# A change to a kernel

A Trainium2 kernel in raw Bass. Each change is traced through the code before it is run; then its result is given, and at the end why.

## The inputs

From the reference program:

~~~python
kernel_name = 'mk_flamingo_gated_d1_seqx_r4_3ad7b4'
~~~

The reference program's inputs, by name, type and shape:

~~~text
x: float32 [32, 100, 256]
ctx_1024: float32 [32, 361, 256]
mask_BxSxS2_bf1: bool [32, 100, 361]
g_xattn: float32 [1]
g_ffn: float32 [1]
L0_xattn_Wq: float32 [256, 256]
L0_xattn_bq: float32 [256]
L0_xattn_Wk: float32 [256, 256]
L0_xattn_bk: float32 [256]
L0_xattn_Wv: float32 [256, 256]
L0_xattn_bv: float32 [256]
L0_xattn_Wo: float32 [256, 256]
L0_xattn_bo: float32 [256]
L0_ffn_q_w: float32 [1024, 256]
L0_ffn_k_w: float32 [1024, 256]
L0_ffn_v_w: float32 [64, 256, 128]
L0_ffn_o_w: float32 [64, 128, 256]
L0_ffn_sel_v_w: float32 [64, 256]
L0_ffn_sel_o_w: float32 [64, 256]
L0_ffn_route_scale: float32 [1]
~~~

## The kernel

This version passes the check below. Parts that the changes do not touch are left out, as marked.

~~~python
from contextlib import ExitStack
import concourse.bass as bass
from concourse import mybir
F32 = mybir.dt.float32
F16 = mybir.dt.float16
U8 = mybir.dt.uint8
ALU = mybir.AluOpType
ACT = mybir.ActivationFunctionType
AX = mybir.AxisListType.X
NB, SQ, SK, D = 32, 100, 361, 256
T = NB * SQ
P = 128
NT = T // P
DC = D // P
XH, XD = 16, 16
XG = P // XD
KC = 3
KW = -(-SK // KC)
SKP = KC * KW
KL = SK - (KC - 1) * KW
H, E, PD = 8, 8, 128
HE = H * E
WS = 64.0
EPS = 1e-5
BIG = 3.4028234663852886e38
NW = 400
NC = T // NW
V_BANK = (2, 0, 1)
def at_least(eng, sem, value):
    if not isinstance(value, int) or value > 0:
        eng.wait_ge(sem, value)
def pass_wait(eng, passed):
    eng.sem_inc(passed, 1)
class Batch:
    def __init__(self, n, par, half):
        self.n, self.par, self.half = n, par, half
    def next(self):
        return Batch(self.n + 1, 1 - self.par, self.half + self.par)
    def before(self):
        return Batch(self.n - 1, 1 - self.par, self.half - (1 - self.par))
def fixed(n):
    return Batch(n, n % 2, n // 2)
def batches(eng, body):
    body(fixed(0))
    body(fixed(1))
    with eng.Fori(1, NB // 2 - 1) as i:
        body(Batch(2 * i, 0, i))
        body(Batch(2 * i + 1, 1, i))
    body(fixed(NB - 2))
    body(fixed(NB - 1))
def is_first(b):
    return isinstance(b.n, int) and b.n == 0
def is_last(b):
    return isinstance(b.n, int) and b.n == NB - 1
class Store:
    def __init__(self, nc, ctx):
        self.nc, self.ctx = nc, ctx
    def sbuf(self, name, shape, dt=F32):
        return self.ctx.enter_context(self.nc.sbuf_tensor(name, shape, dt))
    def psum(self, name, shape):
        return self.ctx.enter_context(self.nc.psum_tensor(name, shape, F32))
    def sem(self, name):
        return self.ctx.enter_context(self.nc.semaphore(name))
    def sems(self, name, n):
        return [self.sem(f"{name}_{i}") for i in range(n)]
def rstd_steps(dve, mv, std, rstd, half, s_step, s_std, base):
    var = mv[:, :, 1]
    dve.tensor_scalar(var, var, EPS, None, ALU.add).then_inc(s_step, 1)
# ... lines 69 to 85 left out
def stage_queries(nc, k, x, g_xattn, g_ffn, wq_t, bq, q_parts):
    with ExitStack() as ctx:
# ... lines 88 to 95 left out
        std, rstd, half = (m.sbuf(n, [P, NT]) for n in ("q_std", "q_rstd", "q_half"))
# ... lines 97 to 105 left out
        s_xn, s_t, s_xnt, s_q, s_hi, s_lo, s_out = (
            m.sem(f"q_s_{n}") for n in ("xn", "t", "xnt", "q", "hi", "lo", "out"))
        with nc.Block() as block:
            @block.sync
            def _(sp):
                for i in range(5):
                    sp.dma_start(xt[:, 5 * i:5 * i + 5, :],
                                 x[640 * i:640 * i + 640, :].rearrange("(t p) d -> p t d", p=P)
                                 ).then_inc(s_x[i], 16)
                sp.dma_start(wq[:, :, :], wq_t.rearrange("(c p) e -> p c e", p=P)).then_inc(s_w, 16)
                sp.dma_start(bqc[:, :], bq).then_inc(s_w, 16)
                for i, g in enumerate((g_xattn, g_ffn)):
                    sp.dma_start(k.tanh_g[:, i:i + 1], g.partition_broadcast(P)).then_inc(s_g, 16)
                for g in range(2):
                    cut = slice(g * T // 2, (g + 1) * T // 2)
                    sp.wait_ge(s_hi, DC * NC // 2 * (g + 1))
                    sp.dma_start(q_parts[0, :, cut].rearrange("(c p) t -> p c t", p=P),
                                 qhi[:, :, cut]).then_inc(s_out, 16)
                    sp.wait_ge(s_lo, DC * NC // 2 * (g + 1))
                    sp.dma_start(q_parts[1, :, cut].rearrange("(c p) t -> p c t", p=P),
                                 qlo[:, :, cut]).then_inc(s_out, 16)
                sp.wait_ge(s_out, 64)
            @block.gpsimd
            def _(pool):
                pool.memset(k.ident[:, :], 0.0).then_inc(s_id, 1)
                pool.wait_ge(s_id, 1)
                pool.affine_select(out=k.ident[:, :], in_=k.ident[:, :], compare_op=ALU.not_equal,
                                   fill=1.0, base=0, pattern=[[-1, P]],
                                   channel_multiplier=1).then_inc(s_id, 1)
            @block.vector
            def _(dve):
                for t in range(NT):
                    if t % 5 == 0:
                        dve.wait_ge(s_x[t // 5], 16)
                    dve.bn_stats(st[:, t, :], xt[:, t, :]).then_inc(s_st, 1)
                dve.wait_ge(s_st, NT)
                for t in range(NT):
                    dve.bn_aggr(mv[:, t, :], st[:, t, :]).then_inc(s_mv, 1)
                dve.wait_ge(s_mv, NT)
                rstd_steps(dve, mv, std, rstd, half, s_step, s_std, 0)
                def normalize(t, par):
                    at_least(dve, s_t, t - 1)
                    dve.tensor_scalar(xn[:, par, :], xt[:, t, :], mv[:, t, 0:1], rstd[:, t:t + 1],
                                      ALU.subtract, ALU.mult).then_inc(s_xn, 1)
                for t in range(NT):
                    normalize(t, t % 2)
                dve.wait_ge(s_w, 32)
                for n in range(DC * NC):
                    c, w = n % DC, n // DC
                    dve.wait_ge(s_hi, n + 1)
                    dve.scalar_tensor_tensor(
                        out=qlo[:, c, w * NW:(w + 1) * NW], in0=pq[:, n % 4, 0:NW],
                        scalar=bqc[:, c:c + 1], in1=qhi[:, c, w * NW:(w + 1) * NW],
                        op0=ALU.add, op1=ALU.subtract).then_inc(s_lo, 1)
            @block.scalar
            def _(act):
                act.wait_ge(s_g, 32)
                act.activation(k.tanh_g[:, :], k.tanh_g[:, :], ACT.Tanh).then_inc(s_tanh, 1)
                act.wait_ge(s_step, 1)
                act.activation(std[:, :], mv[:, :, 1], ACT.Sqrt).then_inc(s_std, 1)
                for t in range(NT):
                    act.wait_ge(s_t, t + 1)
                    act.activation(xnt[:, :, t * P:(t + 1) * P],
                                   pt[:, t % 2, 0:DC * P].rearrange("p (c n) -> p c n", c=DC),
                                   ACT.Copy).then_inc(s_xnt, 1)
                act.wait_ge(s_w, 32)
                for n in range(DC * NC):
                    c, w = n % DC, n // DC
                    act.wait_ge(s_q, n + 1)
                    act.activation(qhi[:, c, w * NW:(w + 1) * NW], pq[:, n % 4, 0:NW],
                                   ACT.Identity, bias=bqc[:, c:c + 1]).then_inc(s_hi, 1)
            @block.tensor
            def _(pe):
                pe.wait_ge(s_id, 2)
                for t in range(NT):
                    pe.wait_ge(s_xn, t + 1)
                    at_least(pe, s_xnt, t - 1)
                    for c in range(DC):
                        last = pe.transpose(pt[:, t % 2, c * P:(c + 1) * P],
                                            xn[:, t % 2, c * P:(c + 1) * P], k.ident[:, :])
                    last.then_inc(s_t, 1)
                pe.wait_ge(s_w, 32)
                pe.wait_ge(s_xnt, NT)
                for n in range(DC * NC):
                    c, w = n % DC, n // DC
                    at_least(pe, s_lo, n - 3)
                    for kc in range(DC):
                        last = pe.matmul(pq[:, n % 4, 0:NW], wq[:, kc, c * P:(c + 1) * P],
                                         xnt[:, kc, w * NW:(w + 1) * NW],
                                         start=kc == 0, stop=kc == DC - 1)
                    last.then_inc(s_q, 1)
def stage_cross(nc, k, x, ctx_t, mask, wk_t, bk, wv_t, bv, wo_t, bo, q_parts, k_parts, x1):
    with ExitStack() as ctx:
        m = Store(nc, ctx)
        wk, wv, wo = (m.sbuf(f"c_{n}", [P, DC, D]) for n in ("wk", "wv", "wo"))
        bkc, bvc = m.sbuf("c_bk", [P, DC]), m.sbuf("c_bv", [P, DC])
        bor = m.sbuf("c_bo", [1, D])
        ones = m.sbuf("c_ones", [P, P])
        bvb = m.sbuf("c_bvb", [P, DC, P])
        tgbo = m.sbuf("c_tgbo", [P, D])
        ctxb = m.sbuf("c_ctx", [P, 2, DC, SK])
# ... lines 207 to 214 left out
        x1b = m.sbuf("c_x1", [SQ, 2, D])
        sm = m.sbuf("c_sm", [SQ, 4, SK])
        nmax = m.sbuf("c_nmax", [SQ, 4])
        ex = m.sbuf("c_ex", [SQ, 4, SKP])
        ext = m.sbuf("c_ext", [KW, 4, KC * SQ])
# ... lines 220 to 222 left out
        rt = m.sbuf("c_rt", [P, DC * SQ])
        an = m.sbuf("c_an", [P, DC * SQ])
        p_s = m.psum("c_ps", [P, 2, 512])
        p_t = m.psum("c_pt", [P, 2, 512])
        p_a = m.psum("c_pa", [P, 512])
        p_p = m.psum("c_pp", [P, 3, 512])
        s_w, s_one, s_zero, s_bvb, s_bo, s_tg = (m.sem(f"c_s_{n}") for n in ("w", "one", "zero", "bvb", "bo", "tg"))
        s_ctx, s_kw, s_kst, s_qst, s_mask, s_x, s_st = (
            m.sems(f"c_s_{n}", 2) for n in ("ctx", "kw", "kst", "qst", "mask", "x", "st"))
        s_k, s_khi, s_klo, s_v, s_vz, s_mb, s_xb = (
            m.sem(f"c_s_{n}") for n in ("k", "khi", "klo", "v", "vz", "mb", "xb"))
        s_s, s_sm, s_ex, s_t, s_ext, s_pv = (m.sem(f"c_s_{n}") for n in ("s", "sm", "ex", "tr", "ext", "pv"))
        s_pass_dve, s_pass_pool, s_pass_sp = (m.sem(f"c_s_pass_{n}") for n in ("dve", "pool", "sp"))
        s_rd, s_rdx, s_r, s_rt, s_an, s_o, s_x1 = (
            m.sem(f"c_s_{n}") for n in ("rd", "rdx", "r", "rt", "an", "o", "x1"))
        with nc.Block() as block:
            @block.sync
            def _(sp):
                def load_ctx(b):
                    at_least(sp, s_v, KC * (b.n - 1))
                    sp.dma_start(ctxb[:, b.par, :, :],
                                 ctx_t[b.n, :, :].rearrange("(c p) s -> p c s", p=P)
                                 ).then_inc(s_ctx[b.par], 16)
                def load_queries(b):
                    at_least(sp, s_s, XH * (b.n - 1))
                    for ab in range(2):
                        for r in range(4):
                            row = 64 * ab + XD * r
                            src = q_parts[r // 2, :, bass.ds(b.n * SQ, SQ)].rearrange(
                                "(j a d) q -> a d j q", a=2, d=XD)
                            sp.dma_start(qst[row:row + XD, b.par, ab::2, :], src[ab]).then_inc(s_qst[b.par], 16)
                def load_rest(b):
                    at_least(sp, s_mb, b.n - 1)
                    pass_wait(sp, s_pass_sp)
                    sp.dma_start(mraw[:, b.par, :], mask[b.n, :, :]).then_inc(s_mask[b.par], 16)
                    at_least(sp, s_xb, b.n - 1)
                    sp.dma_start(xb[:, b.par, :], x[bass.ds(b.n * SQ, SQ), :]).then_inc(s_x[b.par], 16)
                def stack_keys(b):
                    for part, done, src in ((0, s_khi, khi), (1, s_klo, klo)):
                        sp.wait_ge(done, DC * (b.n + 1))
                        sp.dma_start(k_parts[b.par, part, :, :].rearrange("(c p) s -> p c s", p=P),
                                     src[:, b.par, :, :]).then_inc(s_kw[b.par], 16)
                    sp.wait_ge(s_kw[b.par], 32 * (b.half + 1))
                    at_least(sp, s_s, XH * (b.n - 1))
                    for ab in range(2):
                        for r in range(4):
                            row = 64 * ab + XD * r
                            src = k_parts[b.par, r % 2, :, :].rearrange("(j a d) s -> a d j s", a=2, d=XD)
                            sp.dma_start(kst[row:row + XD, b.par, :, :], src[ab]).then_inc(s_kst[b.par], 16)
                def store(b):
                    sp.wait_ge(s_x1, b.n + 1)
                    sp.dma_start(x1[bass.ds(b.n * SQ, SQ), :], x1b[:, b.par, :]).then_inc(s_st[b.par], 16)
                for dst, src in ((wk, wk_t), (wv, wv_t), (wo, wo_t)):
                    sp.dma_start(dst[:, :, :], src.rearrange("(c p) e -> p c e", p=P)).then_inc(s_w, 16)
                for dst, src in ((bkc, bk), (bvc, bv)):
                    sp.dma_start(dst[:, :], src).then_inc(s_w, 16)
                sp.dma_start(bor[:, :], bo.rearrange("(a n) -> a n", a=1)).then_inc(s_w, 16)
                load_ctx(fixed(0))
                load_ctx(fixed(1))
                load_rest(fixed(0))
                sp.wait_ge(s_zero, 1)
                load_queries(fixed(0))
                stack_keys(fixed(0))
                def body(b):
                    if not is_last(b):
                        n = b.next()
                        load_queries(n)
                        load_rest(n)
                        if not is_last(n):
                            load_ctx(n.next())
                        stack_keys(n)
                    if not is_first(b):
                        store(b.before())
                batches(sp, body)
                store(fixed(NB - 1))
                for par in range(2):
                    sp.wait_ge(s_st[par], 16 * NB // 2)
            @block.gpsimd
            def _(pool):
                pool.memset(qst[:, :, :, :], 0.0).then_inc(s_zero, 1)
                pool.memset(vz[:, :, :, :, :, :], 0.0).then_inc(s_zero, 1)
                pool.memset(ex[:, :, :], 0.0).then_inc(s_zero, 1)
                pool.wait_ge(s_tg, 1)
                def body(b):
                    pool.wait_ge(s_mask[b.par], 16 * (b.half + 1))
                    at_least(pool, s_sm, XH * (b.n - 1))
                    pass_wait(pool, s_pass_pool)
                    pool.tensor_scalar(mbias[:, b.par, :], mraw[:, b.par, :], BIG, -BIG,
                                       ALU.mult, ALU.add).then_inc(s_mb, 1)
                    pool.wait_ge(s_x[b.par], 16 * (b.half + 1))
                    at_least(pool, s_x1, b.n - 1)
                    pool.tensor_tensor(xbias[:, b.par, :], xb[:, b.par, :], tgbo[0:SQ, :],
                                       ALU.add).then_inc(s_xb, 1)
                batches(pool, body)
            @block.vector
            def _(dve):
                dve.memset(ones[:, :], 1.0).then_inc(s_one, 1)
                dve.wait_ge(s_w, 96)
                dve.wait_ge(s_one, 1)
                for c in range(DC):
                    dve.tensor_scalar(bvb[:, c, :], ones[:, :], bvc[:, c:c + 1], None,
                                      ALU.mult).then_inc(s_bvb, 1)
                dve.wait_ge(s_bo, 1)
                dve.tensor_scalar(tgbo[:, :], p_p[:, 2, 0:D], k.tanh_g[:, 0:1], None,
                                  ALU.mult).then_inc(s_tg, 1)
                def key_lo(b, c):
                    dve.wait_ge(s_khi, DC * b.n + c + 1)
                    at_least(dve, s_kw[b.par], 32 * b.half)
                    dve.scalar_tensor_tensor(out=klo[:, b.par, c, :], in0=p_p[:, c, 0:SK],
                                             scalar=bkc[:, c:c + 1], in1=khi[:, b.par, c, :],
                                             op0=ALU.add, op1=ALU.subtract).then_inc(s_klo, 1)
                def masked(b, h):
                    if h == 0:
                        dve.wait_ge(s_mb, b.n + 1)
                    dve.wait_ge(s_s, XH * b.n + h + 1)
                    at_least(dve, s_ex, XH * b.n + h - 3)
                    pass_wait(dve, s_pass_dve)
                    dve.tensor_tensor_reduce(
                        out=sm[:, h % 4, :], in0=p_s[0:SQ, h % 2, 0:SK], in1=mbias[:, b.par, :],
                        scale=-0.25, scalar=BIG, op0=ALU.add, op1=ALU.min,
                        accum_out=nmax[:, h % 4:h % 4 + 1]).then_inc(s_sm, 1)
                def copy_ext(b, h):
                    dve.wait_ge(s_t, XH * b.n + h + 1)
                    at_least(dve, s_pv, XH * b.n + h - 3)
                    dve.tensor_copy(ext[:, h % 4, :], p_t[0:KW, h % 2, 0:KC * SQ]).then_inc(s_ext, 1)
                def rden_spread(b):
                    dve.wait_ge(s_ex, XH * (b.n + 1))
                    dve.reciprocal(rden[:, :], den[:, b.par, :]).then_inc(s_rd, 1)
                    dve.wait_ge(s_rd, b.n + 1)
                    at_least(dve, s_r, b.n)
                    dve.tensor_copy(rdx[:, :, :], rden[:, :].unsqueeze(2).broadcast_to([SQ, XH, XD])
                                    ).then_inc(s_rdx, 1)
                def normalize(b):
                    dve.wait_ge(s_pv, XH * (b.n + 1))
                    dve.wait_ge(s_rt, b.n + 1)
                    at_least(dve, s_o, b.n)
                    dve.tensor_tensor(an[:, :], p_a[:, 0:DC * SQ], rt[:, :], ALU.mult).then_inc(s_an, 1)
                def residual(b):
                    dve.wait_ge(s_o, b.n + 1)
                    dve.wait_ge(s_xb, b.n + 1)
                    at_least(dve, s_st[b.par], 16 * b.half)
                    dve.scalar_tensor_tensor(out=x1b[:, b.par, :], in0=p_p[0:SQ, 2, 0:D],
                                             scalar=k.tanh_g[0:SQ, 0:1], in1=xbias[:, b.par, :],
                                             op0=ALU.mult, op1=ALU.add).then_inc(s_x1, 1)
                key_lo(fixed(0), 0)
                key_lo(fixed(0), 1)
                def body(b):
                    for i in range(XH + 4):
                        if i >= 4:
                            copy_ext(b, i - 4)
                        if i < XH:
                            masked(b, i)
                        if i in (1, 2) and not is_last(b):
                            key_lo(b.next(), i - 1)
                        if i == 4 and not is_first(b):
                            residual(b.before())
                        if i == XH + 1:
                            rden_spread(b)
                    normalize(b)
                batches(dve, body)
                residual(fixed(NB - 1))
            @block.scalar
            def _(act):
                def key_hi(b, c):
                    act.wait_ge(s_k, DC * b.n + c + 1)
                    at_least(act, s_kw[b.par], 32 * b.half)
                    act.activation(khi[:, b.par, c, :], p_p[:, c, 0:SK], ACT.Identity,
                                   bias=bkc[:, c:c + 1]).then_inc(s_khi, 1)
                def values(b, c):
                    if c == 0:
                        at_least(act, s_pv, XH * (b.n - 1))
                    act.wait_ge(s_v, KC * b.n + c + 1)
                    rows = KW if c < KC - 1 else KL
                    act.activation(vz[0:rows, b.par, c, :, 0:3:2, :],
                                   p_p[0:rows, V_BANK[c], 0:D].rearrange("p (j a d) -> p j a d", a=2, d=XD),
                                   ACT.Copy).then_inc(s_vz, 1)
                def exp(b, h):
                    if h == 0:
                        at_least(act, s_rd, b.n - 1)
                    act.wait_ge(s_sm, XH * b.n + h + 1)
                    at_least(act, s_t, XH * b.n + h - 3)
                    act.activation(ex[:, h % 4, 0:SK], sm[:, h % 4, :], ACT.Exp, scale=-1.0,
                                   bias=nmax[:, h % 4:h % 4 + 1],
                                   accum_out=den[:, b.par, h:h + 1]).then_inc(s_ex, 1)
                def copy_rt(b):
                    act.wait_ge(s_r, b.n + 1)
                    at_least(act, s_an, b.n)
                    act.activation(rt[:, :], p_p[:, 2, 0:DC * SQ], ACT.Copy).then_inc(s_rt, 1)
                act.wait_ge(s_zero, 3)
                key_hi(fixed(0), 0)
                key_hi(fixed(0), 1)
                for c in range(KC):
                    values(fixed(0), c)
                def body(b):
                    for i in range(XH + 3):
                        if i in (1, 2) and not is_last(b):
                            key_hi(b.next(), i - 1)
                        if i < XH:
                            exp(b, i)
                        if i == 5 and not is_last(b):
                            values(b.next(), 0)
                    if not is_last(b):
                        values(b.next(), 1)
                        values(b.next(), 2)
                    copy_rt(b)
                batches(act, body)
            @block.tensor
            def _(pe):
                def keys(b, c):
                    if c == 0:
                        pe.wait_ge(s_ctx[b.par], 16 * (b.half + 1))
                    at_least(pe, s_vz, KC * b.n - 1 + c)
                    for kc in range(DC):
                        last = pe.matmul(p_p[:, c, 0:SK], wk[:, kc, c * P:(c + 1) * P],
                                         ctxb[:, b.par, kc, :], start=kc == 0, stop=kc == DC - 1)
                    last.then_inc(s_k, 1)
                def values(b, c):
                    if c == 0:
                        at_least(pe, s_x1, b.n - 1)
                    else:
                        pe.wait_ge(s_klo, DC * b.n + c)
                    rows = KW if c < KC - 1 else KL
                    for kc in range(DC):
                        last = pe.matmul(p_p[0:rows, V_BANK[c], 0:D],
                                         ctxb[:, b.par, kc, c * KW:c * KW + rows], wv[:, kc, :],
                                         start=kc == 0, stop=kc == DC - 1)
                    last.then_inc(s_v, 1)
                def scores(b, h):
                    if h == 0:
                        pe.wait_ge(s_kst[b.par], 128 * (b.half + 1))
                        pe.wait_ge(s_qst[b.par], 128 * (b.half + 1))
                    at_least(pe, s_sm, XH * b.n + h - 1)
                    pe.matmul(p_s[0:SQ, h % 2, 0:SK], qst[:, b.par, h, :], kst[:, b.par, h // 2, :],
                              start=True, stop=True).then_inc(s_s, 1)
                def turn(b, h):
                    pe.wait_ge(s_ex, XH * b.n + h + 1)
                    at_least(pe, s_ext, XH * b.n + h - 1)
                    for c in range(KC):
                        last = pe.transpose(p_t[0:KW, h % 2, c * SQ:(c + 1) * SQ],
                                            ex[:, h % 4, c * KW:(c + 1) * KW], k.ident[0:SQ, 0:SQ])
                    last.then_inc(s_t, 1)
                def attend(b, h):
                    if h == 0:
                        pe.wait_ge(s_vz, KC * (b.n + 1))
                        at_least(pe, s_an, b.n)
                    pe.wait_ge(s_ext, XH * b.n + h + 1)
                    row, col, odd = 32 * (h % XG // 2), SQ * (h // XG), h % 2
                    for c in range(KC):
                        v = vz[:, b.par, c, h // 2, :, :].rearrange("p a d -> p (a d)")
                        last = pe.matmul(p_a[row:row + 32, col:col + SQ], v[:, XD * odd:XD * odd + 32],
                                         ext[:, h % 4, c * SQ:(c + 1) * SQ],
                                         start=odd == 0 and c == 0, stop=odd == 1 and c == KC - 1)
                    last.then_inc(s_pv, 1)
                def turn_rden(b):
                    pe.wait_ge(s_rdx, b.n + 1)
                    pe.wait_ge(s_vz, KC * b.n + KC + (0 if is_last(b) else 1))
                    at_least(pe, s_x1, b.n)
                    for c in range(DC):
                        src = rdx[:, c * XG:(c + 1) * XG, :].rearrange("p h d -> p (h d)")
                        last = pe.transpose(p_p[:, 2, c * SQ:(c + 1) * SQ], src, k.ident[0:SQ, 0:SQ])
                    last.then_inc(s_r, 1)
                def project(b):
                    pe.wait_ge(s_an, b.n + 1)
                    for c in range(DC):
                        last = pe.matmul(p_p[0:SQ, 2, 0:D], an[:, c * SQ:(c + 1) * SQ], wo[:, c, :],
                                         start=c == 0, stop=c == DC - 1)
                    last.then_inc(s_o, 1)
                pe.wait_ge(s_w, 96)
                pe.wait_ge(s_bvb, DC)
                for c in range(DC):
                    pe.matmul(p_p[:, 2, 0:D], bvb[:, c, :], wo[:, c, :], start=c == 0, stop=False)
                pe.matmul(p_p[:, 2, 0:D], ones[0:1, :], bor[:, :], start=False,
                          stop=True).then_inc(s_bo, 1)
                keys(fixed(0), 0)
                keys(fixed(0), 1)
                pe.wait_ge(s_tg, 1)
                for c in range(KC):
                    values(fixed(0), c)
                def body(b):
                    for i in range(XH + 5):
                        if i < XH:
                            scores(b, i)
                        if i in (0, 1) and not is_last(b):
                            keys(b.next(), i)
                        if i == 2 and not is_first(b):
                            project(b.before())
                        if i == 4 and not is_last(b):
                            values(b.next(), 0)
                        if 3 <= i < XH + 3:
                            turn(b, i - 3)
                        if i in (XH, XH + 1) and not is_last(b):
                            values(b.next(), i - XH + 1)
                        if i >= 5:
                            attend(b, i - 5)
                        if i == XH + 3:
                            turn_rden(b)
                batches(pe, body)
                project(fixed(NB - 1))
def stage_experts_in(nc, k, x1, sel_t, q_t, k_t, v_t, rs, qk_out, v_out):
    with ExitStack() as ctx:
        m = Store(nc, ctx)
# ... lines 524 to 531 left out
        std, rstd, half = (m.sbuf(n, [P, NT]) for n in ("e_std", "e_rstd", "e_half"))
# ... lines 533 to 548 left out
        p_t = m.psum("e_pt", [P, 2, 512])
# ... lines 550 to 555 left out
        s_whi, s_wlo, s_xn, s_t, s_xhi, s_xlo, s_l, s_p, s_g = (
            m.sem(f"e_s_{n}") for n in ("whi", "wlo", "xn", "tr", "xhi", "xlo", "l", "p", "g"))
# ... lines 558 to 561 left out
        NG = NT * 2 * H
        QF = 4
        with nc.Block() as block:
            @block.sync
            def _(sp):
                for u in range(2):
                    sp.sem_inc(s_qo[u], 16)
                sp.dma_start(sst[:, :, :], sel_t.rearrange("(c p) e -> p c e", p=P)).then_inc(s_sel, 16)
                sp.dma_start(rsb[:, :], rs.partition_broadcast(P)).then_inc(s_rs, 16)
                for i in range(5):
                    sp.dma_start(x1t[:, 5 * i:5 * i + 5, :],
                                 x1[640 * i:640 * i + 640, :].rearrange("(t p) d -> p t d", p=P)
                                 ).then_inc(s_x[i], 16)
                sp.dma_start(wst[:, 0, :, :], q_t.rearrange("(c p) n -> p c n", p=P)).then_inc(s_wq, 16)
                sp.dma_start(wst[:, 1, :, :], k_t.rearrange("(c p) n -> p c n", p=P)).then_inc(s_wk, 16)
                with sp.Fori(0, H) as i:
                    for u in range(2):
                        sp.wait_ge(s_qe, QF + NC * (2 * i + u + 1))
                        sp.dma_start(qk_out[2 * i + u, :, :], qko[:, u, :]).then_inc(s_qo[u], 16)
                with sp.Fori(0, H // 2) as i:
                    for g in range(5):
                        sp.wait_ge(s_vo, 50 * i + 10 * (g + 1) + 2)
                        sp.dma_start(
                            v_out[640 * g:640 * g + 640, bass.ds(i * 2 * PD, 2 * PD)].rearrange(
                                "(t p) n -> p t n", p=P),
                            vout[:, 5 * g:5 * g + 5, :, :].rearrange("p t a d -> p t (a d)")
                        ).then_inc(s_vst[g], 16)
                for g in range(5):
                    sp.wait_ge(s_vst[g], 16 * (1 + H // 2))
                for u in range(2):
                    sp.wait_ge(s_qo[u], 16 * (H + 1))
# ... lines 593 to 819 left out
def stage_attention_out(nc, k, x1, qk, v, o_w, y):
    SCALE = PD ** -0.5 / WS ** 2
    GB = 4
    GC = GB * SQ
    NGR = NB // GB
    TT = 3
    ACT_PAIRS = ((3,), (1, 3), (1, 3))
    DVE_PAIRS = tuple(tuple(q for q in range(4) if q not in a) for a in ACT_PAIRS)
    ACT_TURN, DVE_TURN = sum(map(len, ACT_PAIRS)), sum(map(len, DVE_PAIRS))
    ACT_HEAD = NGR * ACT_TURN + len(ACT_PAIRS[-1])
    DVE_HEAD = NGR * DVE_TURN + len(DVE_PAIRS[-1])
    PIECES = NGR // 2
    PIECE = E * D // PIECES
    class Tile:
        def __init__(self, h, j, place, last=False):
# ... lines 835 to 838 left out
    def slot(x, r):
        return sum(map(len, ACT_PAIRS[:x.place])) + r
# ... lines 841 to 870 left out
    with ExitStack() as ctx:
# ... lines 872 to 875 left out
        ex, ext = m.sbuf("a_ex", [SQ, GC]), m.sbuf("a_ext", [SQ, GC])
# ... lines 877 to 882 left out
        p_s, p_t, p_c = (m.psum(f"a_p{n}", [P, 512]) for n in "stc")
        p_y = m.psum("o_py", [P, 4, 2, D])
        s_q, s_k, s_v = (m.sems(f"a_s_{n}", 2) for n in ("q", "k", "v"))
        s_s, s_mx, s_mxs, s_ex, s_rs, s_n, s_t, s_ext, s_c, s_hi, s_lo = (
            m.sem(f"a_s_{n}") for n in ("s", "mx", "mxs", "ex", "rs", "n", "t", "ext", "c", "hi", "lo"))
# ... lines 888 to 892 left out
        ACT_AHEAD, DVE_AHEAD = len(ACT_PAIRS[-1]), len(DVE_PAIRS[-1])
        POOL_AHEAD = 2 * ACT_HEAD
        with nc.Block() as block:
            @block.sync
            def _(sp):
                def load(b, h, j):
                    at_least(sp, s_s, b.n - 1)
                    pass_wait(sp, s_pass_sp)
                    tok = bass.ds(j * GC, GC)
                    sp.dma_start(qb[:, b.par, :], qk[h, :, tok]).then_inc(s_q[b.par], 16)
                    sp.dma_start(kb[:, b.par, :], qk[h + H, :, tok]).then_inc(s_k[b.par], 16)
                    at_least(sp, s_c, b.n - 1)
                    pass_wait(sp, s_pass_sp)
                    sp.dma_start(vb[:, b.par, :, :], v[tok, bass.ds(h * PD, PD)].rearrange(
                        "(i q) d -> q i d", i=GB)).then_inc(s_v[b.par], 16)
                sp.dma_start(wst[:, :], o_w[:, 0:E * D]).then_inc(s_w, 16)
                load(fixed(0), 0, 0)
                load(fixed(1), 0, 1)
                sp.dma_start(main[:, :, :], x1.rearrange("(t p) d -> p t d", p=P)).then_inc(s_x, 16)
                with sp.Fori(1, NGR // 2) as jj:
                    for u in range(2):
                        load(Batch(2 * jj + u, u, jj), 0, 2 * jj + u)
                with sp.Fori(1, H) as h:
                    sp.wait_ge(s_wlo, PIECES * h)
                    pass_wait(sp, s_pass_sp)
                    sp.dma_start(wst[:, :], o_w[:, bass.ds(h * E * D, E * D)]).then_inc(s_w, 16)
                    with sp.Fori(0, NGR // 2) as jj:
                        for u in range(2):
                            load(Batch(NGR * h + 2 * jj + u, u, NGR // 2 * h + jj), h, 2 * jj + u)
                for g in range(5):
                    sp.wait_ge(s_end, g + 1)
                    sp.dma_start(y[640 * g:640 * g + 640, :].rearrange("(t p) d -> p t d", p=P),
                                 main[:, 5 * g:5 * g + 5, :]).then_inc(s_y, 16)
                sp.wait_ge(s_y, 80)
            @block.gpsimd
            def _(pool):
                pool.memset(side[:, :, :], 0.0).then_inc(s_pool, POOL_AHEAD)
                def normalize(b):
                    pool.wait_ge(s_rs, b.n + 1)
                    rows = ex[:, :].rearrange("p (i s) -> p i s", i=GB)
                    pool.tensor_tensor(rows, rows, rsum[:, :].unsqueeze(2).broadcast_to([SQ, GB, SQ]),
                                       ALU.mult).then_inc(s_n, 1)
                def tile(h, buf, x):
                    pool.wait_ge(s_side, DVE_AHEAD + x.dve + len(DVE_PAIRS[x.place]))
                    for r in range(len(ACT_PAIRS[x.place])):
                        for j in range(2):
                            n = 2 * (x.act + r) + j
                            pool.wait_ge(s_av, 2 * ACT_AHEAD + n + 1)
                            pool.wait_ge(s_pool, POOL_AHEAD + n)
                            pass_wait(pool, s_pass_pool)
                            pool.tensor_tensor(side[:, x.t, :], side[:, x.t, :],
                                               tmp[:, slot(x, r), j, :], ALU.add).then_inc(s_pool, 1)
                def group(b, tiles):
                    for i, one in enumerate(tiles):
                        one()
                        if i == 0:
                            normalize(b)
                    if not tiles:
                        normalize(b)
                attention_alone(pool, group)
                heads(pool, group, tile, lambda h: None, lambda h, buf, jj: None, lambda: None)
# ... lines 954 to 968 left out
                def copy_ext(b):
                    dve.wait_ge(s_t, b.n + 1)
                    at_least(dve, s_c, b.n)
                    dve.tensor_copy(ext[:, :], p_t[0:SQ, 0:GC]).then_inc(s_ext, 1)
# ... lines 973 to 1067 left out
                def scores(b):
                    pe.wait_ge(s_q[b.par], 16 * (b.half + 1))
                    pe.wait_ge(s_k[b.par], 16 * (b.half + 1))
                    at_least(pe, s_ex, b.n)
                    for i in range(GB):
                        cut = slice(i * SQ, (i + 1) * SQ)
                        last = pe.matmul(p_s[0:SQ, cut], qb[:, b.par, cut], kb[:, b.par, cut],
                                         start=True, stop=True)
                    last.then_inc(s_s, 1)
                def turn(b):
                    pe.wait_ge(s_n, b.n + 1)
                    at_least(pe, s_ext, b.n)
                    for i in range(GB):
                        cut = slice(i * SQ, (i + 1) * SQ)
                        last = pe.transpose(p_t[0:SQ, cut], ex[:, cut], k.ident[0:SQ, 0:SQ])
                    last.then_inc(s_t, 1)
                def attend(b):
                    pe.wait_ge(s_v[b.par], 16 * (b.half + 1))
                    pe.wait_ge(s_ext, b.n + 1)
                    at_least(pe, s_lo, b.n)
                    for i in range(GB):
                        cut = slice(i * SQ, (i + 1) * SQ)
                        last = pe.matmul(p_c[:, cut], vb[:, b.par, i, :], ext[:, cut], start=True, stop=True)
                    last.then_inc(s_c, 1)
# ... lines 1092 to 1133 left out
    k.ident = m.sbuf("ident", [P, P])
    k.tanh_g = m.sbuf("tanh_g", [P, 2])
    k.gates = m.sbuf("gates", [P, NT * 2 * HE])
    return k
def flamingo(nc, x, ctx_t, mask, g_xattn, g_ffn, wq, bq, wk, bk, wv, bv, wo, bo, sel, qw, kw, vw, ow, rs, y):
    def scratch(name, shape, dt=F32):
        return nc.dram_tensor(name, shape, dt, kind="Internal").ap()
# ... lines 1141 to 1151 left out
def kernel(**inputs):
# ... lines 1153 to 1181 left out
    args = [nc.dram_tensor(n, a.shape, mybir.dt.from_np(a.dtype), kind="ExternalInput").ap()
            for n, a in ins.items()]
    y = nc.dram_tensor("y", (T, D), F32, kind="ExternalOutput").ap()
# ... lines 1185 to 1188 left out
~~~

## The check

Each version is built for the chip and then run in the instruction-level simulator with its race detector on. The run must end, and the outputs must be finite and agree with the reference within bounds. A version can fail by a data race, a semaphore race, a deadlock, NaN or inf, wrong values, a read of memory that it has not written, or a refusal by the build. The simulator fills memory that was never written with NaN and refuses most reads of bytes that still belong to an earlier tile. The race detector takes semaphore waits and drains, with what follows from them, as order. Queue order serves between TensorE's matmuls and transposes, except in the row-tile case below; on another engine it does not order a compute instruction's write after an earlier compute instruction's read, whatever the distance. It also counts as data races, when nothing orders them, two engines on one PSUM bank and 32-partition quadrant, reads included; two matmuls from different row tiles of one tiling mode into one bank and quadrant; and two Pool instructions in which different Q7 cores both read or both write the same 16 partitions, the cores being counted from each operand's start partition. A wait on an engine's compute instruction covers its earlier compute instructions. Most reads of SBUF or PSUM bytes last written under another tensor's name are refused, padding included.

## Change 1, to the kernel above

~~~diff
--- before.py
+++ after.py
@@ -25,7 +25,6 @@
 BIG = 3.4028234663852886e38
 NW = 400
 NC = T // NW
-V_BANK = (2, 0, 1)
 def at_least(eng, sem, value):
     if not isinstance(value, int) or value > 0:
         eng.wait_ge(sem, value)
@@ -195,6 +194,13 @@
                                          start=kc == 0, stop=kc == DC - 1)
                     last.then_inc(s_q, 1)
 def stage_cross(nc, k, x, ctx_t, mask, wk_t, bk, wv_t, bv, wo_t, bo, q_parts, k_parts, x1):
+    LAG_T, LAG_C, LAG_A = 3, 4, 5
+    ACT_COPIES = (1, 4, 7, 10, 13, 15)
+    def lagging(b, i, lag, work):
+        if i >= lag:
+            work(b, i - lag)
+        elif not is_first(b):
+            work(b.before(), i - lag + XH)
     with ExitStack() as ctx:
         m = Store(nc, ctx)
         wk, wv, wo = (m.sbuf(f"c_{n}", [P, DC, D]) for n in ("wk", "wv", "wo"))
@@ -224,17 +230,28 @@
         an = m.sbuf("c_an", [P, DC * SQ])
         p_s = m.psum("c_ps", [P, 2, 512])
         p_t = m.psum("c_pt", [P, 2, 512])
-        p_a = m.psum("c_pa", [P, 512])
+        p_a = m.psum("c_pa", [P, 2, 256])
         p_p = m.psum("c_pp", [P, 3, 512])
         s_w, s_one, s_zero, s_bvb, s_bo, s_tg = (m.sem(f"c_s_{n}") for n in ("w", "one", "zero", "bvb", "bo", "tg"))
         s_ctx, s_kw, s_kst, s_qst, s_mask, s_x, s_st = (
             m.sems(f"c_s_{n}", 2) for n in ("ctx", "kw", "kst", "qst", "mask", "x", "st"))
         s_k, s_khi, s_klo, s_v, s_vz, s_mb, s_xb = (
             m.sem(f"c_s_{n}") for n in ("k", "khi", "klo", "v", "vz", "mb", "xb"))
-        s_s, s_sm, s_ex, s_t, s_ext, s_pv = (m.sem(f"c_s_{n}") for n in ("s", "sm", "ex", "tr", "ext", "pv"))
+        s_s, s_sm, s_ex, s_t, s_extd, s_exta, s_pv = (
+            m.sem(f"c_s_{n}") for n in ("s", "sm", "ex", "tr", "extd", "exta", "pv"))
         s_pass_dve, s_pass_pool, s_pass_sp = (m.sem(f"c_s_pass_{n}") for n in ("dve", "pool", "sp"))
         s_rd, s_rdx, s_r, s_rt, s_an, s_o, s_x1 = (
             m.sem(f"c_s_{n}") for n in ("rd", "rdx", "r", "rt", "an", "o", "x1"))
+        def wait_copy(eng, b, h):
+            if h < 0:
+                if is_first(b):
+                    return
+                b, h = b.before(), h + XH
+            by_act = sum(j in ACT_COPIES for j in range(h + 1))
+            if h in ACT_COPIES:
+                eng.wait_ge(s_exta, len(ACT_COPIES) * b.n + by_act)
+            else:
+                eng.wait_ge(s_extd, (XH - len(ACT_COPIES)) * b.n + h + 1 - by_act)
         with nc.Block() as block:
             @block.sync
             def _(sp):
@@ -342,9 +359,11 @@
                         scale=-0.25, scalar=BIG, op0=ALU.add, op1=ALU.min,
                         accum_out=nmax[:, h % 4:h % 4 + 1]).then_inc(s_sm, 1)
                 def copy_ext(b, h):
+                    if h in ACT_COPIES:
+                        return
                     dve.wait_ge(s_t, XH * b.n + h + 1)
                     at_least(dve, s_pv, XH * b.n + h - 3)
-                    dve.tensor_copy(ext[:, h % 4, :], p_t[0:KW, h % 2, 0:KC * SQ]).then_inc(s_ext, 1)
+                    dve.tensor_copy(ext[:, h % 4, :], p_t[0:KW, h % 2, 0:KC * SQ]).then_inc(s_extd, 1)
                 def rden_spread(b):
                     dve.wait_ge(s_ex, XH * (b.n + 1))
                     dve.reciprocal(rden[:, :], den[:, b.par, :]).then_inc(s_rd, 1)
@@ -356,7 +375,7 @@
                     dve.wait_ge(s_pv, XH * (b.n + 1))
                     dve.wait_ge(s_rt, b.n + 1)
                     at_least(dve, s_o, b.n)
-                    dve.tensor_tensor(an[:, :], p_a[:, 0:DC * SQ], rt[:, :], ALU.mult).then_inc(s_an, 1)
+                    dve.tensor_tensor(an[:, :], p_a[:, b.par, 0:DC * SQ], rt[:, :], ALU.mult).then_inc(s_an, 1)
                 def residual(b):
                     dve.wait_ge(s_o, b.n + 1)
                     dve.wait_ge(s_xb, b.n + 1)
@@ -367,20 +386,24 @@
                 key_lo(fixed(0), 0)
                 key_lo(fixed(0), 1)
                 def body(b):
-                    for i in range(XH + 4):
-                        if i >= 4:
-                            copy_ext(b, i - 4)
-                        if i < XH:
-                            masked(b, i)
-                        if i in (1, 2) and not is_last(b):
-                            key_lo(b.next(), i - 1)
-                        if i == 4 and not is_first(b):
+                    for i in range(XH):
+                        lagging(b, i, LAG_C, copy_ext)
+                        masked(b, i)
+                        if i in (3, 5) and not is_last(b):
+                            key_lo(b.next(), i // 2 - 1)
+                        if i == 2 and not is_first(b):
+                            rden_spread(b.before())
+                        if i == 7 and not is_first(b):
+                            normalize(b.before())
+                        if i == 10 and not is_first(b):
                             residual(b.before())
-                        if i == XH + 1:
-                            rden_spread(b)
-                    normalize(b)
                 batches(dve, body)
-                residual(fixed(NB - 1))
+                last = fixed(NB - 1)
+                for i in range(XH, XH + LAG_C):
+                    lagging(last, i, LAG_C, copy_ext)
+                rden_spread(last)
+                normalize(last)
+                residual(last)
             @block.scalar
             def _(act):
                 def key_hi(b, c):
@@ -394,7 +417,7 @@
                     act.wait_ge(s_v, KC * b.n + c + 1)
                     rows = KW if c < KC - 1 else KL
                     act.activation(vz[0:rows, b.par, c, :, 0:3:2, :],
-                                   p_p[0:rows, V_BANK[c], 0:D].rearrange("p (j a d) -> p j a d", a=2, d=XD),
+                                   p_p[0:rows, c, 0:D].rearrange("p (j a d) -> p j a d", a=2, d=XD),
                                    ACT.Copy).then_inc(s_vz, 1)
                 def exp(b, h):
                     if h == 0:
@@ -413,40 +436,51 @@
                 key_hi(fixed(0), 1)
                 for c in range(KC):
                     values(fixed(0), c)
+                def copy_ext(b, h):
+                    if h not in ACT_COPIES:
+                        return
+                    act.wait_ge(s_t, XH * b.n + h + 1)
+                    at_least(act, s_pv, XH * b.n + h - 3)
+                    act.activation(ext[:, h % 4, :], p_t[0:KW, h % 2, 0:KC * SQ], ACT.Copy
+                                   ).then_inc(s_exta, 1)
                 def body(b):
-                    for i in range(XH + 3):
-                        if i in (1, 2) and not is_last(b):
-                            key_hi(b.next(), i - 1)
-                        if i < XH:
-                            exp(b, i)
-                        if i == 5 and not is_last(b):
-                            values(b.next(), 0)
-                    if not is_last(b):
-                        values(b.next(), 1)
-                        values(b.next(), 2)
-                    copy_rt(b)
+                    for i in range(XH):
+                        lagging(b, i, LAG_C, copy_ext)
+                        if i in (2, 4) and not is_last(b):
+                            key_hi(b.next(), i // 2 - 1)
+                        if i == 6 and not is_first(b):
+                            copy_rt(b.before())
+                        exp(b, i)
+                        if i in (8, 12, 14) and not is_last(b):
+                            values(b.next(), (8, 12, 14).index(i))
                 batches(act, body)
+                last = fixed(NB - 1)
+                for i in range(XH, XH + LAG_C):
+                    lagging(last, i, LAG_C, copy_ext)
+                copy_rt(last)
             @block.tensor
             def _(pe):
-                def keys(b, c):
-                    if c == 0:
-                        pe.wait_ge(s_ctx[b.par], 16 * (b.half + 1))
-                    at_least(pe, s_vz, KC * b.n - 1 + c)
-                    for kc in range(DC):
-                        last = pe.matmul(p_p[:, c, 0:SK], wk[:, kc, c * P:(c + 1) * P],
-                                         ctxb[:, b.par, kc, :], start=kc == 0, stop=kc == DC - 1)
-                    last.then_inc(s_k, 1)
-                def values(b, c):
-                    if c == 0:
-                        at_least(pe, s_x1, b.n - 1)
-                    else:
-                        pe.wait_ge(s_klo, DC * b.n + c)
+                def keys(b, c, kc):
+                    if kc == 0:
+                        if c == 0:
+                            pe.wait_ge(s_ctx[b.par], 16 * (b.half + 1))
+                        at_least(pe, s_vz, KC * b.n - 2 + c if not is_first(b) else 0)
+                    last = pe.matmul(p_p[:, c, 0:SK], wk[:, kc, c * P:(c + 1) * P],
+                                     ctxb[:, b.par, kc, :], start=kc == 0, stop=kc == DC - 1)
+                    if kc == DC - 1:
+                        last.then_inc(s_k, 1)
+                def values(b, c, kc):
+                    if kc == 0:
+                        if c == KC - 1:
+                            at_least(pe, s_x1, b.n - 1)
+                        else:
+                            pe.wait_ge(s_klo, DC * b.n + c + 1)
                     rows = KW if c < KC - 1 else KL
-                    for kc in range(DC):
-                        last = pe.matmul(p_p[0:rows, V_BANK[c], 0:D],
-                                         ctxb[:, b.par, kc, c * KW:c * KW + rows], wv[:, kc, :],
-                                         start=kc == 0, stop=kc == DC - 1)
-                    last.then_inc(s_v, 1)
+                    last = pe.matmul(p_p[0:rows, c, 0:D],
+                                     ctxb[:, b.par, kc, c * KW:c * KW + rows], wv[:, kc, :],
+                                     start=kc == 0, stop=kc == DC - 1)
+                    if kc == DC - 1:
+                        last.then_inc(s_v, 1)
                 def scores(b, h):
                     if h == 0:
                         pe.wait_ge(s_kst[b.par], 128 * (b.half + 1))
@@ -456,7 +490,7 @@
                               start=True, stop=True).then_inc(s_s, 1)
                 def turn(b, h):
                     pe.wait_ge(s_ex, XH * b.n + h + 1)
-                    at_least(pe, s_ext, XH * b.n + h - 1)
+                    wait_copy(pe, b, h - 2)
                     for c in range(KC):
                         last = pe.transpose(p_t[0:KW, h % 2, c * SQ:(c + 1) * SQ],
                                             ex[:, h % 4, c * KW:(c + 1) * KW], k.ident[0:SQ, 0:SQ])
@@ -464,60 +498,64 @@
                 def attend(b, h):
                     if h == 0:
                         pe.wait_ge(s_vz, KC * (b.n + 1))
-                        at_least(pe, s_an, b.n)
-                    pe.wait_ge(s_ext, XH * b.n + h + 1)
+                        at_least(pe, s_an, b.n - 1)
+                    wait_copy(pe, b, h)
                     row, col, odd = 32 * (h % XG // 2), SQ * (h // XG), h % 2
                     for c in range(KC):
                         v = vz[:, b.par, c, h // 2, :, :].rearrange("p a d -> p (a d)")
-                        last = pe.matmul(p_a[row:row + 32, col:col + SQ], v[:, XD * odd:XD * odd + 32],
+                        last = pe.matmul(p_a[row:row + 32, b.par, col:col + SQ], v[:, XD * odd:XD * odd + 32],
                                          ext[:, h % 4, c * SQ:(c + 1) * SQ],
                                          start=odd == 0 and c == 0, stop=odd == 1 and c == KC - 1)
                     last.then_inc(s_pv, 1)
                 def turn_rden(b):
                     pe.wait_ge(s_rdx, b.n + 1)
-                    pe.wait_ge(s_vz, KC * b.n + KC + (0 if is_last(b) else 1))
+                    pe.wait_ge(s_vz, KC * (b.n + (1 if is_last(b) else 2)))
                     at_least(pe, s_x1, b.n)
                     for c in range(DC):
                         src = rdx[:, c * XG:(c + 1) * XG, :].rearrange("p h d -> p (h d)")
                         last = pe.transpose(p_p[:, 2, c * SQ:(c + 1) * SQ], src, k.ident[0:SQ, 0:SQ])
                     last.then_inc(s_r, 1)
-                def project(b):
-                    pe.wait_ge(s_an, b.n + 1)
-                    for c in range(DC):
-                        last = pe.matmul(p_p[0:SQ, 2, 0:D], an[:, c * SQ:(c + 1) * SQ], wo[:, c, :],
-                                         start=c == 0, stop=c == DC - 1)
-                    last.then_inc(s_o, 1)
+                def project(b, c):
+                    if c == 0:
+                        pe.wait_ge(s_an, b.n + 1)
+                    last = pe.matmul(p_p[0:SQ, 2, 0:D], an[:, c * SQ:(c + 1) * SQ], wo[:, c, :],
+                                     start=c == 0, stop=c == DC - 1)
+                    if c == DC - 1:
+                        last.then_inc(s_o, 1)
                 pe.wait_ge(s_w, 96)
                 pe.wait_ge(s_bvb, DC)
                 for c in range(DC):
                     pe.matmul(p_p[:, 2, 0:D], bvb[:, c, :], wo[:, c, :], start=c == 0, stop=False)
                 pe.matmul(p_p[:, 2, 0:D], ones[0:1, :], bor[:, :], start=False,
                           stop=True).then_inc(s_bo, 1)
-                keys(fixed(0), 0)
-                keys(fixed(0), 1)
+                for n in range(DC * DC):
+                    keys(fixed(0), n // DC, n % DC)
                 pe.wait_ge(s_tg, 1)
-                for c in range(KC):
-                    values(fixed(0), c)
+                for n in range(KC * DC):
+                    values(fixed(0), n // DC, n % DC)
+                ahead = {0: (keys, 0, 0), 1: (keys, 0, 1), 2: (keys, 1, 0), 3: (keys, 1, 1),
+                         6: (values, 0, 0), 7: (values, 0, 1), 10: (values, 1, 0), 11: (values, 1, 1),
+                         12: (values, 2, 0), 13: (values, 2, 1)}
+                behind = {5: (turn_rden,), 8: (project, 0), 9: (project, 1)}
                 def body(b):
-                    for i in range(XH + 5):
-                        if i < XH:
-                            scores(b, i)
-                        if i in (0, 1) and not is_last(b):
-                            keys(b.next(), i)
-                        if i == 2 and not is_first(b):
-                            project(b.before())
-                        if i == 4 and not is_last(b):
-                            values(b.next(), 0)
-                        if 3 <= i < XH + 3:
-                            turn(b, i - 3)
-                        if i in (XH, XH + 1) and not is_last(b):
-                            values(b.next(), i - XH + 1)
-                        if i >= 5:
-                            attend(b, i - 5)
-                        if i == XH + 3:
-                            turn_rden(b)
+                    for i in range(XH):
+                        scores(b, i)
+                        if i in ahead and not is_last(b):
+                            work, *args = ahead[i]
+                            work(b.next(), *args)
+                        if i in behind and not is_first(b):
+                            work, *args = behind[i]
+                            work(b.before(), *args)
+                        lagging(b, i, LAG_T, turn)
+                        lagging(b, i, LAG_A, attend)
                 batches(pe, body)
-                project(fixed(NB - 1))
+                last = fixed(NB - 1)
+                for i in range(XH, XH + LAG_A):
+                    lagging(last, i, LAG_T, turn)
+                    lagging(last, i, LAG_A, attend)
+                turn_rden(last)
+                for c in range(DC):
+                    project(last, c)
 def stage_experts_in(nc, k, x1, sel_t, q_t, k_t, v_t, rs, qk_out, v_out):
     with ExitStack() as ctx:
         m = Store(nc, ctx)
~~~

### Trace

1. The hunks, in order.
- `V_BANK` goes; values of chunk c now use `p_p` bank c.
- `stage_cross` gets `LAG_T, LAG_C, LAG_A = 3, 4, 5`, six `ACT_COPIES`, and `lagging`, which runs the tail of batch b-1 inside body b.
- `p_a` goes from `[P, 512]` to `[P, 2, 256]`, indexed by `b.par`.
- `s_ext` splits into `s_extd` and `s_exta`; `wait_copy` picks one.
- DVE: copies skip ACT heads; `rden_spread`, `normalize`, `residual` of b-1 move to i = 2, 7, 10; `key_lo` to 3, 5.
- ACT: takes heads 1, 4, 7, 10, 13, 15; `key_hi` at 2, 4; `copy_rt` of b-1 at 6; values at 8, 12, 14.
- PE: keys, values, project go out one matmul at a time by the tables `ahead` and `behind`; the waits on `s_vz`, `s_x1`, `s_klo`, `s_an` change; epilogues follow the loops.

2. `wait_copy` counts. For h = 0, `by_act` = 0, so the wait is `s_extd >= 10n+1`. For h = 1 it is `s_exta >= 6n+1`. For h = 4, ACT's second copy, 6n+2. For h = 15, `by_act` = 6, giving 6n+6; h = 14 gives 10n+15-5 = 10n+10. At h-2 = -1 it turns to head 15 of b-1, 6n. Each number equals the increments made by that copy.

3. `p_t` banks. DVE copies head 14 from bank 0 while ACT copies head 15 from bank 1. `turn(b, h)` rewrites bank h % 2 only after `wait_copy(pe, b, h - 2)`. Within one bank successive copies are separated by a turn, so the two readers never meet there. `ext` slot h % 4 is guarded by `at_least(..., s_pv, XH * b.n + h - 3)`, which is attend h-4.

4. `p_p` banks 0 and 1. `keys(b+1, 0)` waits `s_vz >= 3(b+1)-2 = 3b+1`, the ACT read of values(b, 0) in bank 0; c = 1 waits 3b+2. `values(b+1, 0)` waits `s_klo >= 2(b+1)+1`, the last reader of the keys in bank 0; c = 1 waits one more. DVE's `key_lo` follows ACT through `s_khi`. Both banks are ordered.

5. `p_p` bank 2. `turn_rden(b-1)` at PE i = 5 waits `s_vz >= 3(b+1)`, all value copies of b, and `s_x1 >= b-1`. `project(b-1)` at 8 and 9 waits `s_an >= b`, and normalize came after `s_rt`, so ACT has read the bank. `values(b+1, 2)` at 12 waits `s_x1 >= b`, residual(b-1) done. The prologue's value chunk 2 follows `s_tg`. Bank 2 is in order as well.

6. Does a cycle of waits exist? Middle body b: PE i = 5 needs DVE's spread at i = 2, which needs `s_ex >= 16b`, made in body b-1. ACT `copy_rt` at 6 needs PE i = 5. DVE normalize at 7 needs that and `s_pv >= 16b`, attend(b-1, 15), at PE i = 4. PE i = 8 needs DVE i = 7. DVE residual at 10 needs PE i = 9, and PE i = 12 needs it. ACT values at 8, 12, 14 need PE at 7, 11, 13. SP's `load_ctx(b+2)` needs `s_v >= 3(b+1)`, PE i = 13, and stack_keys(b+1) is needed only by body b+1. All edges point forward; no deadlock.

7. The new `p_a`. Its bytes per partition are 2 × 256 × 4 = 2048: both parities lie in one 2 KiB bank. The halves differ in columns, not in bank. The old `at_least(pe, s_an, b.n)` made attend(b, 0) follow normalize(b-1); the new one, `b.n - 1`, covers only normalize(b-2). Can a matmul of batch b therefore meet DVE's read for b-1? The read is `dve.tensor_tensor(an[:, :], p_a[:, b.par, 0:DC * SQ], rt[:, :], ALU.mult)`, over all four quadrants.

8. Order for body 1. PE: attend(1,0) at i = 5, attend(1,1) at i = 6, then at i = 7 scores(1,7), turn(1,4), attend(1,2); project(0) at i = 8 is the first to wait `s_an >= 1`. DVE at i = 7: copy_ext(1,3), masked(1,7), normalize(0).
- attend(1,0) and attend(1,1): masked(1,7) waits `s_s >= 24`, scores(1,7), issued after both. The Trainium skill's tensor engine page says matmuls complete in program order, so both precede the read.
- attend(1,2): it is issued after scores(1,7), so that wait does not cover it.

9. Is attend(1,2) closed from another side? Waits before normalize(0) on DVE: `s_t >= 20` is turn(1,3), PE i = 6; `s_pv >= 16` is attend(0,15); copy_ext(1,3) asks `s_pv >= 16` too; `s_rt >= 1` comes from `copy_rt(0)`, behind turn_rden(0) at PE i = 5; `s_ex >= 20` is exp(1,3). None reaches attend(1,2). In the other direction, attend(1,2) follows turn(1,4), which waits `s_ex >= 21` (exp(1,4)) and the copy of head 2, and its own wait is again the copy of head 2, made by DVE at i = 6. None comes after normalize(0). So the pair is unordered both ways.

10. Quadrants: for h = 2, `row = 32 * (2 % 8 // 2)` = 32, so attend(1,2) writes partitions 32 to 63, columns 256 to 355 of the bank. normalize(0) reads partitions 32 to 63, columns 0 to 199 of that bank. The Trainium skill's PSUM page says disjoint columns in one bank and quadrant still collide between engines, and the check counts it as a data race. It recurs in each body from 1 to 31.

11. Accumulation bits, briefly. attend(b, 0) with start clears the bits of quadrant 0 across both halves. Groups of b-1 have all ended on PE by then, and data is kept, so the sums stay right. Head 8's start likewise comes after heads 0 and 1 are complete.

12. Remaining buffers. `rden` rewritten by a later reciprocal: normalize in between waits `s_rt`, which follows `s_rdx`. `den` is guarded by `s_rd >= b-1` at exp(b, 0). `vz` of b+1 waits `s_pv >= 16b`. These hold.

13. Weighing: values, counts and progress come out sound. The one fault is the missing order between attend(b,2) and normalize(b-1) in the shared bank of `p_a`, present on every schedule as an unordered pair. The forecast is a data race by PSUM bank conflict, first met in body 1.

Verdict before the run: it fails with a data race (chance of passing: 4 in 100).

### Result

The version failed with a data race.

~~~text
PsumBankConflict: PSUM bank conflict (core 0): DVE READ(c_pa) and the earlier PE WRITE(c_pa) both use PSUM bank 4, partitions 32-63, and nothing orders them: the earlier instruction is PE instruction #257 and engine DVE is only synchronized with PE instructions through #250.
Prior Instruction I-2553 :  PE Matmult out=[dt.float32@c_pa_set+16640:[[512, 32], [1, 100]]] in=[dt.float32@c_ext_set+800:[[1200, 121], [1, 100]], dt.float32@c_v_set+1968:[[2304, 121], [1, 32]]] start_tensor_calc=False stop_tensor_calc=False tile_size=(128, 32) tile_position=(0, 32)  update:S[c_s_pv]++1
Current Instruction I-998 : DVE TensorTensor wait:S[c_s_rt]>=1 out=[dt.float32@c_an_set:[[200, 128], [1, 200]]] in=[dt.float32@c_pa_set:[[512, 128], [1, 200]], dt.float32@c_rt_set:[[200, 128], [1, 200]]] op=AluOpType.mult  update:S[c_s_an]++1
~~~

## Trying a fix

Steps 7 to 10 found it: I-2553, PE #257, is the last matmul of attend(1,2), with +16640 being row 32 and parity 1; I-998 is normalize(0), synchronized only through #250. A repair must put head 2 behind `s_an`; waiting at head 0 would deadlock.

~~~diff
--- before.py
+++ after.py
@@ -500,4 +500,6 @@
                         pe.wait_ge(s_vz, KC * (b.n + 1))
                         at_least(pe, s_an, b.n - 1)
+                    elif h == 2:
+                        at_least(pe, s_an, b.n)
                     wait_copy(pe, b, h)
                     row, col, odd = 32 * (h % XG // 2), SQ * (h // XG), h % 2
~~~

Heads 0 and 1 precede `scores(b, 7)`, hence the read; head 2 and all later heads now follow normalize(b-1). The new risk is a cycle, but normalize(b-1) needs PE only through `scores(b, 7)` and ACT through `copy_rt` at 6, all issued before attend(b,2). Body 0 skips the wait, and the epilogue adds no such pair. PSUM use is unchanged at eight banks. A second hidden fault is the remaining doubt. Chance of passing: 90 in 100.

The patched version deadlocked.

~~~text
DeadlockException: Deadlock detected!
simulate(): machine quiescent with 5 timeline(s) still parked — deadlock:
  The program has branches, so an instruction said to be still to come may never run.
  Core 0: PE is stuck at I-3685 (EventSemaphore, just before kernel.py:495): c_s_ex (Sem149) is 512 and must be >= 513. Everything found on this core that adds to it has run; ACT I-2263 (Activation, kernel.py:427) is the last in program order.
  Core 0: SP is stuck at I-773 (DMACopy, kernel.py:291): c_s_x1 (Sem163) is 31 and must be >= 32. DVE I-1646 (TensorScalarPtr, kernel.py:383) would add 1, but comes 3 instructions after I-1641, where DVE is stuck.
[cut]
~~~

### A second try, on top of the first

The bank conflict no longer shows: the first cause held, and a fault it hid appears. PE at I-3685 wants `s_ex` at 513, while 32 batches of 16 heads make 512. In the epilogue, `range(XH, XH + LAG_A)` runs i = 16 to 20 and calls `turn` with i - 3 = 13 to 17; `turn(last, 16)` at i = 19 waits for 16 * 31 + 16 + 1 = 513. The change's new loop dropped the old bound `i < XH + 3`. PE therefore never issues the last attends, and SP waits for residual(31) with `s_x1` at 31. The message is cut after SP. A repair must restore the bound for `turn` alone, since `attend` needs i = 16 to 20 for heads 11 to 15. The copy epilogues on DVE and ACT run i = 16 to 19, heads 12 to 15, and are right.

~~~diff
--- before.py
+++ after.py
@@ -554,5 +554,6 @@
                 last = fixed(NB - 1)
                 for i in range(XH, XH + LAG_A):
-                    lagging(last, i, LAG_T, turn)
+                    if i < XH + LAG_T:
+                        lagging(last, i, LAG_T, turn)
                     lagging(last, i, LAG_A, attend)
                 turn_rden(last)
~~~

Turns now stop at head 15 and attends finish at i = 20, so `s_pv` reaches 512. The spread needs `s_ex` at 512; `turn_rden`, `copy_rt`, normalize, project and residual then follow in a forward chain, and SP's last store gets `s_x1` at 32. No write or wait is added. What remains is the short epilogue, where bank 2 is passed on by `s_r`, `s_rt`, `s_an` and `s_o`, and later stages that the change leaves alone. Chance of passing: 94 in 100.

The patched version passed the check.

The last run confirms both patches together: with the bound back, `stage_cross` drains and the conflict stays away. The epilogue edit was not run alone, and nothing was run on a chip. The patch cures both faults. It gives up a little of the double buffering. The change already put heads 3 and later behind normalize(b-1), because `project(b-1, 0)` waits for `s_an` at PE i = 8; now head 2 follows that read too, and only heads 0 and 1 come before it. The first try's "must" is too strict: by the code, normalize(b-1) could instead wait through `s_pv` for attend(b,2), as head 3 is behind `s_an` already. That was not run.

## Why change 1 failed

Two rules decide the case. First, one engine at a time may use a PSUM bank and quadrant, disjoint columns included; the PSUM page and the first message agree. Before the change, `at_least(pe, s_an, b.n)` at head 0 put every `attend` matmul of a batch behind the previous normalize. On a chip, overlapping accesses raise `PSUM_COLLISION` and mostly spoil the read; how often they would overlap is not run.

Second, a wait can end only if its count is among the increments that the program makes. `lagging` tests `i >= lag` and sets no upper bound. Inside `body` that is harmless, as i stays below XH; in a shared epilogue each lag ends at its own i. Before the change, `3 <= i < XH + 3` held turns to sixteen heads, while attends ran on to the end of `range(XH + 5)`.

The trace in hindsight. The forecast of a data race was right, and steps 7 to 10 decided it. The result also bears out step 8 on attend(1,0) and attend(1,1): DVE is synchronized through #250, which follows both.

The trace missed the second fault. Step 6 asks about a cycle only for a middle body and concludes "no deadlock"; the first try's run shows that false. Step 13 is false with it, in "progress come out sound" and in "The one fault". Step 1 lists "epilogues follow the loops", but their index ranges were not followed head by head. That wait needs no cycle: its count has no producer.

Step 6 is also loose on `load_ctx(b+2)`: `s_v >= 3(b+1)` is reached at PE i = 13 of body b-1, not of body b, which does not affect the order there.

The patched version's pass bears out the accumulation reading of step 11 in the simulator. The faults found rest on no left-out lines.

To carry over. When an accumulator is double-buffered in PSUM and the wait on its reader is relaxed by one batch, compute whether the two halves lie in different 2 KiB banks or different quadrants; if not, look for an order, in either direction, between each new-batch matmul into the shared bank and quadrant and the old batch's read. When a pipeline's tail moves into a shared epilogue, also check the last index of every lag against the number of items, and each wait against the total that is ever added.
